# A change to a kernel

A Trainium2 kernel in Tile for eight cores. Each change is traced through the code before it is run; then its result is given, and at the end why.

## The inputs

From the reference program:

~~~python
kernel_name = 'mk_prb_d1_jaxref_r8_ab6775'
_drawn_inputs = setup_float32
def setup_float32(seed: int=0):
    np.random.seed(seed)
    _w = jnp.asarray
    def _L0_attn_setup():
        import jax, jax.numpy as jnp
        import numpy as np
        NUM_HEADS = 16
        PAD_ID = 0.0
        key = jax.random.key(0)
        ks = jax.random.split(key, 9)
        B, T, C = (2, 256, 128)
        x = jax.random.normal(ks[0], (B, T, C), dtype=jnp.float32)
        lim = (6.0 / (C + C)) ** 0.5
        def w(k):
            return jax.random.uniform(k, (C, C), dtype=jnp.float32, minval=-lim, maxval=lim)
        def b(k):
            return jax.random.uniform(k, (C,), dtype=jnp.float32)
        return {'x': x, 'wq_w': w(ks[1]), 'wq_b': b(ks[2]), 'wk_w': w(ks[3]), 'wk_b': b(ks[4]), 'wv_w': w(ks[5]), 'wv_b': b(ks[6]), 'wo_w': w(ks[7]), 'wo_b': b(ks[8])}
    _L0_attn_in = _L0_attn_setup()
    def _L0_ffn_setup():
        import jax, jax.numpy as jnp
        import numpy as np
        N_EXP = 8
        TOP_K = 2
        CAPACITY_FACTOR = 1.25
        key = jax.random.key(0)
        ks = jax.random.split(key, 5)
        B, T, D = (4, 128, 128)
        H = 4 * D
        E = N_EXP
        x = jax.random.normal(ks[0], (B, T, D), jnp.float32)
        gate_w = jax.random.normal(ks[1], (D, E), jnp.float32) * 0.02
        c_fc = jax.random.normal(ks[2], (E, D, H), jnp.float32) * 0.02
        fc_bias = jnp.zeros((E, 1, H), jnp.float32)
        c_proj = jax.random.normal(ks[3], (E, H, D), jnp.float32) * 0.02
        proj_bias = jnp.zeros((E, 1, D), jnp.float32)
        return dict(x=x, gate_w=gate_w, c_fc=c_fc, fc_bias=fc_bias, c_proj=c_proj, proj_bias=proj_bias)
    _L0_ffn_in = _L0_ffn_setup()
    _d = {'L0_attn_x': _L0_attn_in['x'], 'L0_attn_wq_w': _L0_attn_in['wq_w'], 'L0_attn_wq_b': _L0_attn_in['wq_b'], 'L0_attn_wk_w': _L0_attn_in['wk_w'], 'L0_attn_wk_b': _L0_attn_in['wk_b'], 'L0_attn_wv_w': _L0_attn_in['wv_w'], 'L0_attn_wv_b': _L0_attn_in['wv_b'], 'L0_attn_wo_w': _L0_attn_in['wo_w'], 'L0_attn_wo_b': _L0_attn_in['wo_b'], 'L0_ffn_gate_w': _L0_ffn_in['gate_w'], 'L0_ffn_c_fc': _L0_ffn_in['c_fc'], 'L0_ffn_fc_bias': _L0_ffn_in['fc_bias'], 'L0_ffn_c_proj': _L0_ffn_in['c_proj'], 'L0_ffn_proj_bias': _L0_ffn_in['proj_bias']}
    _x0 = _d['L0_attn_x']
    _d['L0_attn_x'] = jax.random.normal(jax.random.fold_in(jax.random.key(0), 1), (8, 512, 128), dtype=_x0.dtype)
    del _x0
    return _d
def setup_float32(seed=0):
    import zlib
    import numpy as np
    out = dict(_drawn_inputs(seed))
    spreads = {'L0_ffn_fc_bias': (0.0, 0.625), 'L0_ffn_proj_bias': (0.0, 0.1)}
    factors = {'L0_attn_wk_b': 8.0}
    for name, (base, spread) in spreads.items():
        noise = np.random.default_rng([zlib.crc32(name.encode()), seed]).standard_normal(out[name].shape)
        drawn = base * np.exp(spread * noise) if base else spread * noise
        out[name] = jnp.asarray(drawn.astype(out[name].dtype))
    for name, factor in factors.items():
        out[name] = (out[name] * factor).astype(out[name].dtype)
    return out
def setup_inputs():
    return {k: jnp.asarray(v).astype(jnp.bfloat16) for k, v in setup_float32(0).items()}
~~~

## The kernel

This version passes the check below.

~~~python
from contextlib import ExitStack
import numpy as np
import concourse.bass as bass
import concourse.tile as tile
from concourse import mybir
from concourse.libnrt import (
    PhysicalAddress,
    get_dma_mask_from_physical,
    logical_to_physical_core_id,
)
F32 = mybir.dt.float32
BF = mybir.dt.bfloat16
U32 = mybir.dt.uint32
F16 = mybir.dt.float16
ALU = mybir.AluOpType
ACTF = mybir.ActivationFunctionType
AX = mybir.AxisListType
ET = mybir.EngineType
GROUPS = [list(range(8))]
ALL = ("core_a", "core_b", "hbm")
C0 = 192
HC = C0 // 2
NS = 8 * C0
def input_shard_spec():
    return {"L0_attn_x": (ALL, None, None)}
def b3(ap, shape, pat, **kw):
    return ap.rearrange(pat, **kw).to_broadcast(shape)
def kernel(tc, ins, outs):
    nc = tc.nc
    x = ins["L0_attn_x"]
    out = outs[0]
    CAP = 1280.0
    SCALE = 8 ** -0.5
    V_ = nc.vector
    G_ = nc.gpsimd
    A_ = nc.scalar
    T_ = nc.tensor
    lt = np.zeros((8, 8), np.float32)
    for p in range(8):
        lt[p, :p] = 1.0
    lt_dram = nc.inline_tensor(lt, name="lt_tab")
    yd = nc.dram_tensor("yd", [NS, 128], BF)
    with (
        tc.sbuf_pool(name="const", bufs=1) as cp,
        tc.sbuf_pool(name="work", bufs=1) as wp,
        tc.sbuf_pool(name="pp", bufs=5) as pp,
        tc.psum_pool(name="psS", bufs=2) as psS,
        tc.psum_pool(name="psV", bufs=1) as psV,
        tc.psum_pool(name="psM", bufs=1) as psM,
        tc.psum_pool(name="psG", bufs=2) as psG,
        tc.manual_schedule(),
        ExitStack() as stack,
    ):
        Y = wp.tile([HC, 16, 128], BF, name="Y")
        Yg = wp.tile([128, 2, 4, 128], BF, name="Yg")
        xgT = wp.tile([128, NS], BF, name="xgT")
        fin = [wp.tile([128, 256], BF, name=f"fin{h}") for h in range(2)]
        acc = wp.tile([128, 4, 128], F32, name="acc")
        NG = 13
        units = [("x", n) for n in range(NG)] + [("g", e) for e in range(8)] + [("x", n) for n in range(NG, 32)]
        live = {}
        hs = {}
        pvs = {}
        def pre_unit(u):
            if u >= len(units):
                return
            kind, n = units[u]
            S = psS.tile([128, 4, 256], F32, name="S", tag="S")
            live[u] = [S, None]
            if kind == "x":
                j, g, kt = n // 8, n % 8 // 4, n % 4
                for i in range(2):
                    if j < 2:
                        q_ = QM[:, :, 128 * j:128 * (j + 1)]
                    else:
                        q_ = QM[:, :, 256:512].rearrange("c i (b p) -> c i b p", p=128)[:, :, :, 64 * (j - 2):64 * (j - 1)]
                    T_.matmul(S[:, 2 * i:2 * i + 2, :].rearrange("p a b -> p (a b)"),
                              lhsT=KM[2 * g + i][:, 128 * kt:128 * (kt + 1)], rhs=q_, start=True, stop=True)
            else:
                for t in range(4):
                    T_.matmul(S[:, t, 0:C0], lhsT=W1[:, n, t:512:4], rhs=xgT[:, C0 * n:C0 * (n + 1)],
                              start=True, stop=True)
        def act_unit(u):
            kind, n = units[u]
            S = live[u][0]
            if kind == "x":
                P = pp.tile([128, 8, 128], BF, name="P", tag="P")
                A_.activation(P[:].rearrange("p h q -> p (h q)"), S[:].rearrange("p a b -> p (a b)"), ACTF.Exp, scale=SCALE)
            else:
                P = pp.tile([128, 4, C0], BF, name="H", tag="H")
                A_.activation(P[:], S[:, :, 0:C0], ACTF.Gelu)
            live[u][1] = P
        def post_unit(u):
            kind, n = units[u]
            P = live.pop(u)[1]
            if kind == "x":
                j, g, kt = n // 8, n % 8 // 4, n % 4
                if n % 8 == 0:
                    pvs[j] = psV.tile([128, 16, 9], F32, name="pv", tag="pv")
                for i in range(8):
                    h = 8 * g + i
                    T_.matmul(pvs[j][:, h, :], lhsT=P[:, i, :], rhs=V[:, kt, h, :],
                              start=(n % 8 == 0 and i == 0), stop=(kt == 3), skip_group_check=True)
            else:
                hs[n] = P
        def y_half(q):
            n, hf = q // 2, q % 2
            if q % 4 == 0:
                pvs["y"] = psG.tile([HC, 4, 128], F32, name="y", tag="g")
            y = pvs["y"]
            for t in range(4):
                T_.matmul(y[:, q % 4, :], lhsT=hs[n][:, t, HC * hf:HC * (hf + 1)], rhs=W2[:, n, t, :],
                          start=(t == 0), stop=(t == 3))
            if q % 4 == 3:
                e2 = n // 2
                V_.tensor_tensor(Y[:, 4 * e2:4 * e2 + 4, :].rearrange("p (e f) d -> p e f d", f=2),
                                 y[:].rearrange("p (e f) d -> p e f d", f=2),
                                 b3(pb[:, 2 * e2:2 * e2 + 2, :], [HC, 2, 2, 128], "p e (o d) -> p e o d", o=1), op=ALU.add)
                nc.sync.dma_start(out=yd[4 * HC * e2:4 * HC * (e2 + 1), :].rearrange("(c p) d -> p c d", p=HC),
                                  in_=Y[:, 4 * e2:4 * e2 + 4, :])
        ot = {}
        def fin1(j, half=2):
            pv = pvs[j]
            if half != 1:
                ot[j] = wp.tile([128, 16, 8], BF, name=f"o{j}")
            sl = [slice(0, 8), slice(8, 16), slice(0, 16)][half]
            n = sl.stop - sl.start
            rec = wp.tile([128, 16], F32, name=f"rec{j}{half}")
            V_.reciprocal(rec[:, sl], pv[:, sl, 8])
            V_.tensor_tensor(ot[j][:, sl, :], pv[:, sl, 0:8], b3(rec[:, sl], [128, n, 8], "p (h o) -> p h o", o=1), op=ALU.mult)
        def fin2(j):
            pso = psM.tile([128, 128], BF, name="pso", tag="m")
            T_.transpose(pso[:], ot[j][:].rearrange("p h d -> p (h d)"), ident[:])
            oT = wp.tile([128, 128], BF, name=f"oT{j}")
            V_.tensor_scalar(oT[:], pso[:], colsT[:, 1:2], None, op0=ALU.add)
            ot[j] = oT
        def fin3(j):
            psa = psM.tile([128, 256], F32, name="psa", tag="m")
            if j < 2:
                T_.matmul(psa[:, 0:128], lhsT=ot[j][:], rhs=WT[:, 3, :], start=True, stop=True)
                V_.tensor_tensor(acc[:, j, :], acc[:, j, :], psa[:, 0:128], op=ALU.add)
            else:
                sl = slice(64 * (j - 2), 64 * (j - 1))
                for b in range(2):
                    T_.matmul(psa[sl, 128 * b:128 * (b + 1)], lhsT=ot[j][:, 64 * b:64 * (b + 1)], rhs=WT[:, 3, :],
                              start=True, stop=True)
                V_.tensor_tensor(fin[1][sl, :], acc[sl, 2:4, :].rearrange("p j d -> p (j d)"), psa[sl, :], op=ALU.add)
        eps = cp.tile([128, 1], F32, name="eps")
        V_.memset(eps[:], 1e-5)
        ones = cp.tile([128, 128], BF, name="ones")
        V_.memset(ones[:], 1.0)
        eps4 = cp.tile([128, 4], F32, name="eps4")
        V_.memset(eps4[:], 1e-5)
        mhalf = cp.tile([128, 4], F32, name="mhalf")
        V_.memset(mhalf[:], -0.5)
        scr = cp.tile([128, 1], F32, name="scr")
        A_.activation(scr[:], eps[:], ACTF.Exp)
        KM = [wp.tile([128, 512], BF, name=f"KM{r}") for r in range(4)]
        QM = wp.tile([128, 4, 512], BF, name="QM")
        V_.memset(KM[0][:], 0.0)
        V_.memset(KM[1][:], 0.0)
        outbuf = [cp.tile([128, 8, 256], BF, name=f"outbuf{h}") for h in range(2)]
        V_.memset(outbuf[0][:], 0.0)
        ones1 = cp.tile([1, 128], F32, name="ones1")
        V_.memset(ones1[:], 1.0)
        ident = cp.tile([128, 128], BF, name="ident")
        G_.memset(ident[:], 0.0)
        G_.affine_select(out=ident[:], in_=ident[:], compare_op=ALU.not_equal, fill=1.0, base=0,
                         pattern=[[-1, 128]], channel_multiplier=1)
        hm = cp.tile([128, 16], F32, name="hm")
        G_.memset(hm[:], 1.0)
        G_.affine_select(out=hm[:], in_=hm[:], compare_op=ALU.is_ge, fill=0.0, base=0,
                         pattern=[[-8, 16]], channel_multiplier=1)
        G_.affine_select(out=hm[:], in_=hm[:], compare_op=ALU.is_ge, fill=0.0, base=7,
                         pattern=[[8, 16]], channel_multiplier=-1)
        hm4 = cp.tile([128, 4], F32, name="hm4")
        V_.tensor_reduce(hm4[:], hm[:].rearrange("p (r i) -> p i r", i=4), axis=AX.X, op=ALU.add)
        hx = cp.tile([128, 4, 128], BF, name="hx")
        G_.tensor_copy(hx[:], b3(hm4[:], [128, 4, 128], "p (h o) -> p h o", o=1))
        X = cp.tile([128, 4, 128], BF, name="X")
        nc.sync.dma_start(out=X[:], in_=x[:, :, :].rearrange("a (p j) c -> p (a j) c", j=4))
        W4 = [cp.tile([128, 128], BF, name=f"W4{i}") for i in range(4)]
        colb = cp.tile([128, 2], BF, name="colb")
        gw = cp.tile([128, 8], BF, name="gw")
        nc.sync.dma_start(out=W4[0][:], in_=ins["L0_attn_wq_w"][:, :])
        nc.sync.dma_start(out=W4[1][:], in_=ins["L0_attn_wk_w"][:, :])
        nc.sync.dma_start(out=colb[:, 0:1], in_=ins["L0_attn_wq_b"][:].rearrange("(c o) -> c o", o=1))
        nc.sync.dma_start(out=W4[2][:], in_=ins["L0_attn_wv_w"][:, :])
        nc.sync.dma_start(out=gw[:], in_=ins["L0_ffn_gate_w"][:, :])
        nc.sync.dma_start(out=W4[3][:], in_=ins["L0_attn_wo_w"][:, :])
        nc.sync.dma_start(out=colb[:, 1:2], in_=ins["L0_attn_wv_b"][:].rearrange("(c o) -> c o", o=1))
        W1 = cp.tile([128, 8, 512], BF, name="W1")
        W1b = cp.tile([128, 8, 512], BF, name="W1b")
        nc.sync.dma_start(out=W1[127:128, :, :], in_=ins["L0_ffn_fc_bias"][:, :, :].rearrange("e o h -> o e h"))
        for h in range(2):
            sl = slice(4 * h, 4 * h + 4)
            nc.sync.dma_start(out=W1[0:127, sl, :], in_=ins["L0_ffn_c_fc"][sl, 0:127, :].rearrange("e d h -> d e h"))
            nc.sync.dma_start(out=W1b[0:127, sl, :],
                              in_=ins["L0_ffn_c_fc"][sl, 127:128, :].rearrange("e o h -> o e h").broadcast_to([127, 4, 512]))
        px = psS.tile([128, 2, 512], F32, name="px", tag="S")
        pst = psV.tile([128, 4, 128], BF, name="pst", tag="pv")
        pK = psG.tile([128, 512], F32, name="pK", tag="g")
        psw = psG.tile([128, 4, 128], BF, name="psw", tag="g")
        pA = psM.tile([128, 128], F32, name="pA", tag="m")
        st = wp.tile([128, 4, 6], F32, name="st")
        mv = wp.tile([128, 4, 2], F32, name="mv")
        rstd = wp.tile([128, 4], F32, name="rstd")
        ve = wp.tile([128, 4], F32, name="ve")
        xn = wp.tile([128, 4, 128], BF, name="xn")
        xT = wp.tile([128, 512], BF, name="xT")
        xnT = wp.tile([128, 512], BF, name="xnT")
        qT = wp.tile([128, 512], BF, name="qT")
        colsT = cp.tile([128, 2], F32, name="colsT")
        WT = cp.tile([128, 4, 128], BF, name="WT")
        S48 = [128, 4, 8]
        S248 = [128, 2, 4, 8]
        pre = wp.tile(S248, F32, name="pre")
        psg = px[:, 1, 0:40].rearrange("p (j e) -> p j e", e=8)
        def rpow(a, b):
            G_.tensor_tensor(ve[:, a:b], mv[:, a:b, 1], eps4[:, a:b], op=ALU.add)
            G_.tensor_tensor(rstd[:, a:b], ve[:, a:b], mhalf[:, a:b], op=ALU.pow)
        def warmup(n, o=pK):
            for _ in range(n):
                T_.matmul(o[:, 0:128], lhsT=ones[:], rhs=ones[:], start=True, stop=True)
        def qmask(i, a, b):
            V_.tensor_scalar(QM[:, i, a:b], qT[:, a:b], hm4[:, i:i + 1], None, op0=ALU.mult)
        def kmask(r):
            G_.tensor_copy(KM[r][32 * r:32 * r + 32, :], kb[32 * r:32 * r + 32, :])
        def norm(j, eng=V_):
            eng.tensor_scalar(xn[:, j, :], X[:, j, :], mv[:, j, 0:1], rstd[:, j:j + 1],
                              op0=ALU.subtract, op1=ALU.mult)
            if j < 3:
                T_.transpose(pst[:, j, :], xn[:, j, :], ident[:])
        warmup(17)
        for j in range(4):
            T_.matmul(px[:, 0, 128 * j:128 * (j + 1)], lhsT=X[:, j, :], rhs=ident[:], start=True, stop=True)
        for i in range(2):
            T_.transpose(psw[:, i, :], W4[i][:], ident[:])
        warmup(8)
        V_.bn_stats(st[:, 0, :], X[:, 0, :])
        V_.bn_aggr(mv[:, 0, :], st[:, 0, :])
        rpow(0, 1)
        A_.copy(WT[:, 0:2, :], psw[:, 0:2, :])
        for j in range(1, 4):
            V_.bn_stats(st[:, j, :], X[:, j, :])
        for j in range(1, 4):
            V_.bn_aggr(mv[:, j, :], st[:, j, :])
        rpow(1, 4)
        norm(0)
        T_.transpose(psw[:, 2, :], W4[2][:], ident[:])
        warmup(2)
        A_.copy(xT[:], px[:, 0, :])
        V_.tensor_copy(colsT[:, 0:1], colb[:, 0:1])
        V_.tensor_copy(xnT[:, 0:128], pst[:, 0, :])
        T_.matmul(pK[:, 0:128], lhsT=WT[:, 1, :], rhs=xnT[:, 0:128], start=True, stop=True)
        T_.matmul(pA[:], lhsT=WT[:, 0, :], rhs=xnT[:, 0:128], start=True, stop=True)
        for j in range(4):
            T_.matmul(psg[:, j, :], lhsT=xT[:, 128 * j:128 * (j + 1)], rhs=gw[:], start=True, stop=True)
        T_.matmul(psg[:, 4, :], lhsT=ones[:], rhs=gw[:], start=True, stop=True)
        for r in range(2):
            A_.copy(KM[r][32 * r:32 * r + 32, 0:128], pK[32 * r:32 * r + 32, 0:128])
        A_.copy(WT[:, 2, :], psw[:, 2, :])
        V_.memset(pre[:, :, 0, :], 0.0)
        norm(1)
        V_.tensor_scalar(qT[:, 0:128], pA[:], colsT[:, 0:1], None, op0=ALU.add)
        norm(2)
        norm(3, G_)
        T_.transpose(pst[:, 3, :], xn[:, 3, :], ident[:])
        V_.tensor_tensor(QM[:, :, 0:128], b3(qT[:, 0:128], [128, 4, 128], "p (o q) -> p o q", o=1), hx[:], op=ALU.mult)
        pre_unit(0)
        lg = wp.tile(S48, F32, name="lg")
        V_.tensor_copy(lg[:], psg[:, 4:5, :].to_broadcast(S48))
        V_.tensor_copy(xnT[:, 128:512], pst[:, 1:4, :].rearrange("p a b -> p (a b)"))
        T_.matmul(pK[:, 128:512], lhsT=WT[:, 1, :], rhs=xnT[:, 128:512], start=True, stop=True)
        km = wp.tile([128, 4], F32, name="km")
        V = wp.tile([128, 4, 16, 9], BF, name="V")
        V_.tensor_tensor(km[:], X[:, :, 0], mv[:, :, 0], op=ALU.not_equal)
        V_.tensor_tensor(lg[:], lg[:], mv[:, :, 0:1].to_broadcast(S48), op=ALU.mult)
        V_.tensor_tensor(lg[:], psg[:, 0:4, :], lg[:], op=ALU.subtract)
        for r in range(2):
            V_.tensor_copy(KM[r][32 * r:32 * r + 32, 128:256], pK[32 * r:32 * r + 32, 128:256])
        warmup(8, pA)
        pre_unit(1)
        T_.transpose(psw[:, 3, :], W4[3][:], ident[:])
        kb = wp.tile([128, 512], BF, name="kb")
        V_.tensor_copy(kb[:], pK[:])
        for r in range(2):
            V_.tensor_copy(KM[r][32 * r:32 * r + 32, 256:512], kb[32 * r:32 * r + 32, 256:512])
        V_.tensor_copy(WT[:, 3, :], psw[:, 3, :])
        V_.tensor_copy(V[:, :, :, 8], b3(km[:], [128, 4, 16], "p (j o) -> p j o", o=1))
        psv = psG.tile([128, 4, 128], F32, name="psv", tag="g")
        for j in range(4):
            T_.matmul(psv[:, j, :], lhsT=xnT[:, 128 * j:128 * (j + 1)], rhs=WT[:, 2, :], start=True, stop=True)
        def vcols():
            V_.tensor_scalar(V[:, 0, :, 0:8], psv[:, 0, :].rearrange("p (h d) -> p h d", d=8),
                             km[:, 0:1], None, op0=ALU.mult)
            V_.tensor_tensor(V[:, 1:4, :, 0:8], psv[:, 1:4, :].rearrange("p j (h d) -> p j h d", d=8),
                             b3(km[:, 1:4], [128, 3, 16, 8], "p (j h d) -> p j h d", h=1, d=1), op=ALU.mult)
        def route_q():
            psq = psM.tile([128, 384], F32, name="psq", tag="m")
            T_.matmul(psq[:], lhsT=WT[:, 0, :], rhs=xnT[:, 128:512], start=True, stop=True)
            V_.tensor_scalar(qT[:, 128:512], psq[:], colsT[:, 0:1], None, op0=ALU.add)
        upper = cp.tile([128, 128], BF, name="upper")
        G_.affine_select(out=upper[:], in_=ones[:], compare_op=ALU.is_gt, fill=0.0, base=0,
                         pattern=[[1, 128]], channel_multiplier=-1)
        iota8 = cp.tile([128, 8], F32, name="iota8")
        G_.iota(iota8[:], pattern=[[1, 8]], base=0, channel_multiplier=0, allow_small_or_imprecise_dtypes=True)
        rowno = cp.tile([128, C0], F16, name="rowno")
        G_.iota(rowno[:], pattern=[[1, C0]], base=1, channel_multiplier=0, allow_small_or_imprecise_dtypes=True)
        bo = cp.tile([128, 128], BF, name="bo")
        nc.sync.dma_start(out=bo[:], in_=ins["L0_attn_wo_b"][:].rearrange("(o c) -> o c", o=1).broadcast_to([128, 128]))
        W2 = cp.tile([128, 8, 4, 128], BF, name="W2")
        nc.sync.dma_start(out=W2[:], in_=ins["L0_ffn_c_proj"][:, :, :].rearrange("e (p t) d -> p e t d", t=4))
        pb = cp.tile([HC, 8, 128], BF, name="pb")
        nc.sync.dma_start(out=pb[:], in_=ins["L0_ffn_proj_bias"][:, :, :].rearrange("e o d -> o e d").broadcast_to([HC, 8, 128]))
        pid = nc.sync.partition_id()
        ltm = cp.tile([128, 8], F32, name="ltm")
        nc.sync.dma_start(out=ltm[:], in_=lt_dram[bass.ds(pid, 1), :].broadcast_to([128, 8]))
        m8 = wp.tile([128, 4, 8], F32, name="m8")
        i8 = wp.tile([128, 4, 8], U32, name="i8")
        i8f = wp.tile([128, 2, 4], F32, name="i8f")
        oh = wp.tile(S248, F32, name="oh")
        tot = wp.tile([128, 2, 8], BF, name="tot")
        lower = wp.tile([128, 2, 8], F32, name="lower")
        mine = wp.tile([1, 16], F32, name="mine")
        slot = wp.tile([128, 2, 4], F32, name="slot")
        vk = wp.tile([128, 2, 4], F32, name="vk")
        gidx = wp.tile([128, 2, 4], U32, name="gidx")
        xs = wp.tile([128, 4, 128], BF, name="xs")
        G = wp.tile([128, 4, NS], BF, name="G")
        ohs = wp.tile(S48, F32, name="ohs")
        rsel = wp.tile(S48, F32, name="rsel")
        every = wp.tile([1, 8, 16], F32, name="every")
        dl = wp.tile([128, 4], F32, name="dl")
        ed = wp.tile([128, 4], F32, name="ed")
        wk = wp.tile([128, 2, 4], F32, name="wk")
        wf = wp.tile([128, 2, 4], F32, name="wf")
        for r in (2, 3):
            G_.memset(KM[r][:], 0.0)
        def w1_bias(t):
            sl = slice(2 * t, 2 * t + 2)
            G_.tensor_tensor(W1[0:127, sl, :], W1[0:127, sl, :], W1b[0:127, sl, :], op=ALU.subtract)
        G_.tensor_copy(xs[:], xn[:])
        G_.memset(xs[:, :, 127:128], 1.0)
        kmask(2)
        kmask(3)
        w1_bias(0)
        w1_bias(1)
        G_.memset(outbuf[1][:], 0.0)
        w1_bias(2)
        w1_bias(3)
        def route_a():
            vcols()
            for j in range(4):
                V_.max(m8[:, j, :], lg[:, j, :])
            V_.tensor_tensor(dl[:], m8[:, :, 1], m8[:, :, 0], op=ALU.subtract)
            V_.tensor_tensor(dl[:], dl[:], rstd[:], op=ALU.mult)
            for j in range(4):
                V_.max_index(i8[:, j, :], m8[:, j, :], lg[:, j, :])
            V_.tensor_copy(i8f[:].rearrange("p k j -> p j k"), i8[:, :, 0:2])
            V_.tensor_tensor(oh[:], b3(iota8[:], S248, "p (a b e) -> p a b e", a=1, b=1),
                             b3(i8f[:], S248, "p k (j o) -> p k j o", o=1), op=ALU.is_equal)
            V_.tensor_copy(pre[:, :, 1, :], oh[:, :, 0, :])
            V_.tensor_tensor(pre[:, :, 2, :], oh[:, :, 0, :], oh[:, :, 1, :], op=ALU.add)
            V_.tensor_tensor(pre[:, :, 3, :], pre[:, :, 2, :], oh[:, :, 2, :], op=ALU.add)
            V_.tensor_tensor(tot[:], pre[:, :, 3, :], oh[:, :, 3, :], op=ALU.add)
        def route_b():
            psc = psM.tile([128, 2, 16], F32, name="psc", tag="m")
            T_.matmul(psc[:, 0, :], lhsT=upper[:], rhs=tot[:].rearrange("p k e -> p (k e)"), start=True, stop=True)
            T_.matmul(psc[:, 1, :], lhsT=ones[:], rhs=tot[:].rearrange("p k e -> p (k e)"), start=True, stop=True)
            V_.tensor_copy(lower[:], psc[:, 0, :].rearrange("p (k e) -> p k e", k=2))
            V_.tensor_copy(mine[:], psc[0:1, 1, :])
            V_.tensor_tensor(pre[:], pre[:], b3(lower[:], S248, "p k (o e) -> p k o e", o=1), op=ALU.add)
            qmask(0, 128, 256)
            a48 = wp.tile(S48, F32, name="a48")
            V_.tensor_tensor(a48[:], pre[:, 0], pre[:, 1], op=ALU.add)
            V_.tensor_tensor(ohs[:], oh[:, 0], oh[:, 1], op=ALU.add)
            qmask(1, 128, 256)
            V_.scalar_tensor_tensor(rsel[:], a48[:], 1.0, ohs[:], op0=ALU.add, op1=ALU.mult)
            qmask(2, 128, 256)
            qmask(3, 128, 256)
        def route_c():
            tmp2 = wp.tile(S248, F32, name="tmp2")
            V_.tensor_tensor(tmp2[:], oh[:], b3(rsel[:], S248, "p (o j) e -> p o j e", o=1), op=ALU.mult)
            V_.tensor_reduce(vk[:], tmp2[:], axis=AX.X, op=ALU.add)
            V_.scalar_tensor_tensor(slot[:], i8f[:], float(C0), vk[:], op0=ALU.mult, op1=ALU.add)
            V_.tensor_scalar(vk[:], vk[:], float(C0), None, op0=ALU.is_le)
            V_.scalar_tensor_tensor(gidx[:], slot[:], 1.0, vk[:], op0=ALU.subtract, op1=ALU.mult)
        def hot(t, js=range(4)):
            for j in js:
                for e in (2 * t, 2 * t + 1):
                    V_.tensor_scalar(G[:, j, C0 * e:C0 * (e + 1)], rowno[:], rsel[:, j, e:e + 1], None, op0=ALU.is_equal)
        def moe_in(t, js):
            n = 2 * C0
            for j in js:
                if j == 0:
                    pvs["xg"] = psG.tile([128, n], F32, name=f"psxg{t}", tag="g")
                T_.matmul(pvs["xg"][:], lhsT=xs[:, j, :], rhs=G[:, j, n * t:n * (t + 1)], start=(j == 0), stop=(j == 3))
                if j == 3:
                    V_.tensor_copy(xgT[:, n * t:n * (t + 1)], pvs["xg"][:])
        def exchange(cc):
            inc = cc.remote_dma_broadcast_einops(every[:], mine[:], remote_sem=cc.sems[3], repeat="R p f -> S p R f")
            cc.wait_inc(cc.sems[3], inc, acquire=[every[:]])
            G_.tensor_tensor(acc[:], X[:], b3(bo[:], [128, 4, 128], "p (o c) -> p o c", o=1), op=ALU.add)
        def weights_a():
            A_.activation(ed[:], dl[:], ACTF.Exp)
        def weights_b():
            V_.tensor_scalar(wk[:, 1, :], ed[:], 1.0, None, op0=ALU.add)
            V_.reciprocal(wk[:, 0, :], wk[:, 1, :])
            V_.tensor_tensor(wk[:, 1, :], wk[:, 0, :], ed[:], op=ALU.mult)
            pse = psM.tile([128, 8, 16], F32, name="pse", tag="m")
            T_.matmul(pse[:].rearrange("p r e -> p (r e)"), lhsT=ones1[:], rhs=every[:].rearrange("p r e -> p (r e)"),
                      start=True, stop=True)
            cnt = wp.tile([128, 8, 16], F32, name="cnt")
            V_.tensor_tensor(cnt[:], pse[:], b3(ltm[:], [128, 8, 16], "p (r o) -> p r o", o=1), op=ALU.mult)
            base = wp.tile([128, 2, 8], F32, name="base")
            V_.tensor_reduce(base[:].rearrange("p k e -> p (k e)"), cnt[:].rearrange("p r e -> p e r"), axis=AX.X, op=ALU.add)
            tot1 = wp.tile([128, 8], F32, name="tot1")
            V_.tensor_reduce(tot1[:], pse[:, :, 0:8].rearrange("p r e -> p e r"), axis=AX.X, op=ALU.add)
            V_.tensor_tensor(base[:, 1, :], base[:, 1, :], tot1[:], op=ALU.add)
            V_.tensor_tensor(pre[:], pre[:], b3(base[:], S248, "p k (o e) -> p k o e", o=1), op=ALU.add)
            keep = wp.tile(S248, F32, name="keep")
            V_.tensor_scalar(keep[:], pre[:], CAP, None, op0=ALU.is_lt)
            V_.tensor_tensor(keep[:], keep[:], oh[:], op=ALU.mult)
            V_.tensor_reduce(wf[:], keep[:], axis=AX.X, op=ALU.add)
            V_.tensor_tensor(wf[:], wf[:], wk[:], op=ALU.mult)
            V_.tensor_tensor(wf[:], wf[:], vk[:], op=ALU.mult)
        def gather():
            for j in range(4):
                for k in range(2):
                    G_.indirect_dma_start(Yg[:, k, j, :], None, yd[:, :],
                                          bass.IndirectOffsetOnAxis(gidx[:, k, j:j + 1], 0))
        def combine(j, last):
            V_.scalar_tensor_tensor(acc[:, j, :], Yg[:, 0, j, :], wf[:, 0, j:j + 1], acc[:, j, :], op0=ALU.mult, op1=ALU.add)
            o_ = fin[j // 2][:, 128 * (j % 2):128 * (j % 2 + 1)] if last else acc[:, j, :]
            V_.scalar_tensor_tensor(o_, Yg[:, 1, j, :], wf[:, 1, j:j + 1], acc[:, j, :], op0=ALU.mult, op1=ALU.add)
        def ship(h):
            b = min(h, 1)
            sl = [slice(0, 128), slice(0, 64), slice(64, 128)][h]
            for arm in tc.SwitchCoreId([ET.Pool], n=256):
                r = arm.logical % 8
                src = logical_to_physical_core_id(arm.logical, arm.node_id_4, trn_type="TRN2")
                dst = logical_to_physical_core_id(arm.logical - r, arm.node_id_4, trn_type="TRN2")
                pa = PhysicalAddress.from_phys(dst)
                cc.remote_dma(outbuf[b][sl, r, :], fin[b][sl, :], remote_sem=cc.sems[h], pid=pa.pnc,
                              routing_id=arm.pa.rid, dma_engine_mask=get_dma_mask_from_physical(src, dst))
                if r == 0:
                    n = 0
                    for rr in range(8):
                        s2 = logical_to_physical_core_id(arm.logical + rr, arm.node_id_4, trn_type="TRN2")
                        n += bin(get_dma_mask_from_physical(s2, dst)).count("1")
                    cc.wait_inc(cc.sems[h], n, acquire=[outbuf[b][sl, :, :]])
            ov = out[:, :, :].rearrange("r (p q) c -> p r (q c)", p=128)
            nc.sync.dma_start(out=ov[sl, :, 256 * b:256 * (b + 1)], in_=outbuf[b][sl, :, :])
        route_a()
        cc = stack.enter_context(tc.collective(replica_groups=GROUPS, sems=4,
                                               shared_outs=[every[:], outbuf[0][:], outbuf[1][:]]))
        xu = {n: u for u, (k, n) in enumerate(units) if k == "x"}
        gu = {n: u for u, (k, n) in enumerate(units) if k == "g"}
        hooks = {}
        def at(u, f, *a):
            hooks.setdefault(u, []).append((f, a))
        at(1, route_q)
        at(3, route_b)
        at(4, lambda: V_.tensor_copy(colsT[:, 1:2], colb[:, 1:2]))
        at(4, exchange, cc)
        at(5, hot, 0)
        at(6, hot, 1, (0, 1))
        at(7, fin1, 0)
        at(7, moe_in, 0, (0,))
        at(8, hot, 1, (2, 3))
        at(8, moe_in, 0, (1,))
        at(9, moe_in, 0, (2, 3))
        at(9, hot, 2)
        at(10, moe_in, 1, (0, 1))
        at(11, moe_in, 1, (2, 3))
        at(11, hot, 3, (0, 1))
        at(12, moe_in, 2, range(4))
        at(12, hot, 3, (2, 3))
        at(14, moe_in, 3, (0, 1))
        at(15, moe_in, 3, (2, 3))
        at(15, lambda: [qmask(i, 256, 512) for i in range(4)])
        at(13, fin2, 0)
        at(14, fin3, 0)
        at(6, weights_a)
        at(gu[2], route_c)
        at(xu[15], fin1, 1)
        at(xu[15] + 2, fin2, 1)
        at(xu[15] + 3, fin3, 1)
        at(xu[23], fin1, 2)
        at(xu[23] + 2, fin2, 2)
        at(xu[15] + 4, weights_b)
        last = len(units) - 1
        at(last - 5, combine, 0, True)
        at(last - 4, combine, 1, True)
        at(last - 4, ship, 0)
        at(last - 3, fin1, 3, 0)
        at(last - 3, combine, 2, False)
        at(last - 2, combine, 3, False)
        at(last - 2, fin3, 2)
        at(last - 1, ship, 1)
        q = 0
        for u, n in enumerate((0, 0, 1, 1, 2, 2, 2, 4, 2, 1, 1)):
            for _ in range(n):
                at(gu[0] + u, y_half, q)
                q += 1
        at(gu[7] + 3, gather)
        for u in range(len(units)):
            act_unit(u)
            pre_unit(u + 2)
            post_unit(u)
            for f, a_ in hooks.get(u, []):
                f(*a_)
        fin1(3, 1)
        fin2(3)
        fin3(3)
        ship(2)
~~~

## The check

Each version is built for the chip and then run in the instruction-level simulator with its race detector on. The run must end, and the outputs must be finite and agree with the reference within bounds. A version can fail by a data race, a semaphore race, a deadlock, NaN or inf, wrong values, a read of memory that it has not written, or a refusal by the build. The simulator fills memory that was never written with NaN and refuses most reads of bytes that still belong to an earlier tile. Tile gives a tile its slot at its first write; tiles of one tag take their slots in the order in which the code first writes them, while other ready work may be reordered; a deadlock over slots is found when the kernel is built. The race detector takes semaphore waits and drains, with what follows from them, as order. Queue order serves between TensorE's matmuls and transposes, except in the row-tile case below; on another engine it does not order a compute instruction's write after an earlier compute instruction's read, whatever the distance. It also counts as data races, when nothing orders them, two engines on one PSUM bank and 32-partition quadrant, reads included; two matmuls from different row tiles of one tiling mode into one bank and quadrant; and two Pool instructions in which different Q7 cores both read or both write the same 16 partitions, the cores being counted from each operand's start partition. A wait on an engine's compute instruction covers its earlier compute instructions. Most reads of SBUF or PSUM bytes last written under another tensor's name are refused, padding included.

## Change 1, to the kernel above

~~~diff
--- before.py
+++ after.py
@@ -31,6 +31,7 @@
     out = outs[0]
     CAP = 1280.0
     SCALE = 8 ** -0.5
+    LIM = (80.0 / SCALE) ** 2 / 128
     V_ = nc.vector
     G_ = nc.gpsimd
     A_ = nc.scalar
@@ -85,7 +86,8 @@
             S = live[u][0]
             if kind == "x":
                 P = pp.tile([128, 8, 128], BF, name="P", tag="P")
-                A_.activation(P[:].rearrange("p h q -> p (h q)"), S[:].rearrange("p a b -> p (a b)"), ACTF.Exp, scale=SCALE)
+                A_.activation(P[:].rearrange("p h q -> p (h q)"), S[:].rearrange("p a b -> p (a b)"), ACTF.Exp,
+                              scale=(sc0 if n < 8 else sc1)[:])
             else:
                 P = pp.tile([128, 4, C0], BF, name="H", tag="H")
                 A_.activation(P[:], S[:, :, 0:C0], ACTF.Gelu)
@@ -115,7 +117,7 @@
                 e2 = n // 2
                 V_.tensor_tensor(Y[:, 4 * e2:4 * e2 + 4, :].rearrange("p (e f) d -> p e f d", f=2),
                                  y[:].rearrange("p (e f) d -> p e f d", f=2),
-                                 b3(pb[:, 2 * e2:2 * e2 + 2, :], [HC, 2, 2, 128], "p e (o d) -> p e o d", o=1), op=ALU.add)
+                                 b3(pb[0:HC, 2 * e2:2 * e2 + 2, :], [HC, 2, 2, 128], "p e (o d) -> p e o d", o=1), op=ALU.add)
                 nc.sync.dma_start(out=yd[4 * HC * e2:4 * HC * (e2 + 1), :].rearrange("(c p) d -> p c d", p=HC),
                                   in_=Y[:, 4 * e2:4 * e2 + 4, :])
         ot = {}
@@ -144,7 +146,8 @@
                 for b in range(2):
                     T_.matmul(psa[sl, 128 * b:128 * (b + 1)], lhsT=ot[j][:, 64 * b:64 * (b + 1)], rhs=WT[:, 3, :],
                               start=True, stop=True)
-                V_.tensor_tensor(fin[1][sl, :], acc[sl, 2:4, :].rearrange("p j d -> p (j d)"), psa[sl, :], op=ALU.add)
+                V_.scalar_tensor_tensor(fin[1][sl, :], psa[sl, :], good[sl, :], acc[sl, 2:4, :].rearrange("p j d -> p (j d)"),
+                                        op0=ALU.mult, op1=ALU.add)
         eps = cp.tile([128, 1], F32, name="eps")
         V_.memset(eps[:], 1e-5)
         ones = cp.tile([128, 128], BF, name="ones")
@@ -161,8 +164,10 @@
         V_.memset(KM[1][:], 0.0)
         outbuf = [cp.tile([128, 8, 256], BF, name=f"outbuf{h}") for h in range(2)]
         V_.memset(outbuf[0][:], 0.0)
-        ones1 = cp.tile([1, 128], F32, name="ones1")
-        V_.memset(ones1[:], 1.0)
+        onesf = cp.tile([128, 128], F32, name="onesf")
+        V_.memset(onesf[:], 1.0)
+        good = cp.tile([128, 1], F32, name="good")
+        V_.memset(good[:], 1.0)
         ident = cp.tile([128, 128], BF, name="ident")
         G_.memset(ident[:], 0.0)
         G_.affine_select(out=ident[:], in_=ident[:], compare_op=ALU.not_equal, fill=1.0, base=0,
@@ -215,6 +220,13 @@
         S48 = [128, 4, 8]
         S248 = [128, 2, 4, 8]
         pre = wp.tile(S248, F32, name="pre")
+        rsum = wp.tile([128, 16], F32, name="rsum")
+        hmR = wp.tile([128, 16], BF, name="hmR")
+        sq = wp.tile([128, 512], BF, name="sq")
+        junk = wp.tile([128, 64], F32, name="junk")
+        viol = wp.tile([128, 2], F32, name="viol")
+        sc0 = wp.tile([128, 1], F32, name="sc0")
+        sc1 = wp.tile([128, 1], F32, name="sc1")
         psg = px[:, 1, 0:40].rearrange("p (j e) -> p j e", e=8)
         def rpow(a, b):
             G_.tensor_tensor(ve[:, a:b], mv[:, a:b, 1], eps4[:, a:b], op=ALU.add)
@@ -246,14 +258,17 @@
         for j in range(1, 4):
             V_.bn_aggr(mv[:, j, :], st[:, j, :])
         rpow(1, 4)
+        T_.matmul(px[:, 1, 128:256], lhsT=WT[:, 1, :], rhs=WT[:, 1, :], start=True, stop=True)
         norm(0)
         T_.transpose(psw[:, 2, :], W4[2][:], ident[:])
         warmup(2)
-        A_.copy(xT[:], px[:, 0, :])
         V_.tensor_copy(colsT[:, 0:1], colb[:, 0:1])
+        V_.tensor_reduce(rsum[:], px[:, 1, 128:256].rearrange("p (h d) -> p h d", d=8), axis=AX.X, op=ALU.add,
+                         apply_absolute_value=True)
         V_.tensor_copy(xnT[:, 0:128], pst[:, 0, :])
         T_.matmul(pK[:, 0:128], lhsT=WT[:, 1, :], rhs=xnT[:, 0:128], start=True, stop=True)
         T_.matmul(pA[:], lhsT=WT[:, 0, :], rhs=xnT[:, 0:128], start=True, stop=True)
+        A_.copy(xT[:], px[:, 0, :])
         for j in range(4):
             T_.matmul(psg[:, j, :], lhsT=xT[:, 128 * j:128 * (j + 1)], rhs=gw[:], start=True, stop=True)
         T_.matmul(psg[:, 4, :], lhsT=ones[:], rhs=gw[:], start=True, stop=True)
@@ -261,13 +276,18 @@
             A_.copy(KM[r][32 * r:32 * r + 32, 0:128], pK[32 * r:32 * r + 32, 0:128])
         A_.copy(WT[:, 2, :], psw[:, 2, :])
         V_.memset(pre[:, :, 0, :], 0.0)
+        V_.tensor_tensor(hmR[:], rsum[:], hm[:], op=ALU.mult)
         norm(1)
         V_.tensor_scalar(qT[:, 0:128], pA[:], colsT[:, 0:1], None, op0=ALU.add)
+        A_.activation(sq[:, 0:128], qT[:, 0:128], ACTF.Square)
         norm(2)
         norm(3, G_)
         T_.transpose(pst[:, 3, :], xn[:, 3, :], ident[:])
         V_.tensor_tensor(QM[:, :, 0:128], b3(qT[:, 0:128], [128, 4, 128], "p (o q) -> p o q", o=1), hx[:], op=ALU.mult)
+        T_.matmul(px[:, 1, 64:80], lhsT=sq[:, 0:128], rhs=hmR[:], start=True, stop=True)
+        V_.tensor_scalar(junk[:, 0:16], px[:, 1, 64:80], LIM, 0.0, op0=ALU.is_gt, op1=ALU.add, accum_out=viol[:, 0:1])
         pre_unit(0)
+        T_.matmul(px[:, 1, 80:81], lhsT=onesf[:], rhs=viol[:, 0:1], start=True, stop=True)
         lg = wp.tile(S48, F32, name="lg")
         V_.tensor_copy(lg[:], psg[:, 4:5, :].to_broadcast(S48))
         V_.tensor_copy(xnT[:, 128:512], pst[:, 1:4, :].rearrange("p a b -> p (a b)"))
@@ -275,6 +295,7 @@
         km = wp.tile([128, 4], F32, name="km")
         V = wp.tile([128, 4, 16, 9], BF, name="V")
         V_.tensor_tensor(km[:], X[:, :, 0], mv[:, :, 0], op=ALU.not_equal)
+        V_.tensor_scalar(sc0[:], px[:, 1, 80:81], 0.5, SCALE, op0=ALU.is_lt, op1=ALU.mult)
         V_.tensor_tensor(lg[:], lg[:], mv[:, :, 0:1].to_broadcast(S48), op=ALU.mult)
         V_.tensor_tensor(lg[:], psg[:, 0:4, :], lg[:], op=ALU.subtract)
         for r in range(2):
@@ -311,8 +332,8 @@
         nc.sync.dma_start(out=bo[:], in_=ins["L0_attn_wo_b"][:].rearrange("(o c) -> o c", o=1).broadcast_to([128, 128]))
         W2 = cp.tile([128, 8, 4, 128], BF, name="W2")
         nc.sync.dma_start(out=W2[:], in_=ins["L0_ffn_c_proj"][:, :, :].rearrange("e (p t) d -> p e t d", t=4))
-        pb = cp.tile([HC, 8, 128], BF, name="pb")
-        nc.sync.dma_start(out=pb[:], in_=ins["L0_ffn_proj_bias"][:, :, :].rearrange("e o d -> o e d").broadcast_to([HC, 8, 128]))
+        pb = cp.tile([128, 8, 128], BF, name="pb")
+        nc.sync.dma_start(out=pb[:], in_=ins["L0_ffn_proj_bias"][:, :, :].rearrange("e o d -> o e d").broadcast_to([128, 8, 128]))
         pid = nc.sync.partition_id()
         ltm = cp.tile([128, 8], F32, name="ltm")
         nc.sync.dma_start(out=ltm[:], in_=lt_dram[bass.ds(pid, 1), :].broadcast_to([128, 8]))
@@ -322,7 +343,8 @@
         oh = wp.tile(S248, F32, name="oh")
         tot = wp.tile([128, 2, 8], BF, name="tot")
         lower = wp.tile([128, 2, 8], F32, name="lower")
-        mine = wp.tile([1, 16], F32, name="mine")
+        mine = wp.tile([1, 18], F32, name="mine")
+        V_.memset(mine[:, 17:18], 0.0)
         slot = wp.tile([128, 2, 4], F32, name="slot")
         vk = wp.tile([128, 2, 4], F32, name="vk")
         gidx = wp.tile([128, 2, 4], U32, name="gidx")
@@ -330,7 +352,11 @@
         G = wp.tile([128, 4, NS], BF, name="G")
         ohs = wp.tile(S48, F32, name="ohs")
         rsel = wp.tile(S48, F32, name="rsel")
-        every = wp.tile([1, 8, 16], F32, name="every")
+        keep = wp.tile(S248, F32, name="keep")
+        over = wp.tile([1, 8, 9], F32, name="over")
+        nbad = wp.tile([1, 1], F32, name="nbad")
+        bad = wp.tile([1, 1], U32, name="bad")
+        every = wp.tile([1, 8, 18], F32, name="every")
         dl = wp.tile([128, 4], F32, name="dl")
         ed = wp.tile([128, 4], F32, name="ed")
         wk = wp.tile([128, 2, 4], F32, name="wk")
@@ -369,7 +395,7 @@
             T_.matmul(psc[:, 0, :], lhsT=upper[:], rhs=tot[:].rearrange("p k e -> p (k e)"), start=True, stop=True)
             T_.matmul(psc[:, 1, :], lhsT=ones[:], rhs=tot[:].rearrange("p k e -> p (k e)"), start=True, stop=True)
             V_.tensor_copy(lower[:], psc[:, 0, :].rearrange("p (k e) -> p k e", k=2))
-            V_.tensor_copy(mine[:], psc[0:1, 1, :])
+            V_.tensor_copy(mine[:].rearrange("p (k e) -> p k e", k=2)[:, :, 0:8], psc[0:1, 1, :].rearrange("p (k e) -> p k e", k=2))
             V_.tensor_tensor(pre[:], pre[:], b3(lower[:], S248, "p k (o e) -> p k o e", o=1), op=ALU.add)
             qmask(0, 128, 256)
             a48 = wp.tile(S48, F32, name="a48")
@@ -378,7 +404,17 @@
             qmask(1, 128, 256)
             V_.scalar_tensor_tensor(rsel[:], a48[:], 1.0, ohs[:], op0=ALU.add, op1=ALU.mult)
             qmask(2, 128, 256)
+            V_.tensor_tensor(sq[:, 128:512], qT[:, 128:512], qT[:, 128:512], op=ALU.mult)
             qmask(3, 128, 256)
+            pz = psM.tile([128, 64], F32, name="pz", tag="m")
+            for j in range(3):
+                T_.matmul(pz[:, 16 * j:16 * (j + 1)], lhsT=sq[:, 128 * (j + 1):128 * (j + 2)], rhs=hmR[:], start=True, stop=True)
+            V_.tensor_copy(colsT[:, 1:2], colb[:, 1:2])
+            V_.tensor_scalar(junk[:, 16:64], pz[:, 0:48], LIM, viol[:, 0:1], op0=ALU.is_gt, op1=ALU.add, accum_out=viol[:, 1:2])
+            T_.matmul(pz[:, 48:49], lhsT=onesf[:], rhs=viol[:, 1:2], start=True, stop=True)
+            hot(0, (0,))
+            V_.tensor_scalar(sc1[:], pz[:, 48:49], 0.5, SCALE, op0=ALU.is_lt, op1=ALU.mult)
+            V_.tensor_scalar(mine[:, 8:9], pz[0:1, 48:49], 1000.0, None, op0=ALU.mult)
         def route_c():
             tmp2 = wp.tile(S248, F32, name="tmp2")
             V_.tensor_tensor(tmp2[:], oh[:], b3(rsel[:], S248, "p (o j) e -> p o j e", o=1), op=ALU.mult)
@@ -408,23 +444,94 @@
             V_.tensor_scalar(wk[:, 1, :], ed[:], 1.0, None, op0=ALU.add)
             V_.reciprocal(wk[:, 0, :], wk[:, 1, :])
             V_.tensor_tensor(wk[:, 1, :], wk[:, 0, :], ed[:], op=ALU.mult)
-            pse = psM.tile([128, 8, 16], F32, name="pse", tag="m")
-            T_.matmul(pse[:].rearrange("p r e -> p (r e)"), lhsT=ones1[:], rhs=every[:].rearrange("p r e -> p (r e)"),
+            pse = psM.tile([128, 8, 18], F32, name="pse", tag="m")
+            T_.matmul(pse[:].rearrange("p r e -> p (r e)"), lhsT=onesf[0:1, :], rhs=every[:].rearrange("p r e -> p (r e)"),
                       start=True, stop=True)
-            cnt = wp.tile([128, 8, 16], F32, name="cnt")
-            V_.tensor_tensor(cnt[:], pse[:], b3(ltm[:], [128, 8, 16], "p (r o) -> p r o", o=1), op=ALU.mult)
-            base = wp.tile([128, 2, 8], F32, name="base")
-            V_.tensor_reduce(base[:].rearrange("p k e -> p (k e)"), cnt[:].rearrange("p r e -> p e r"), axis=AX.X, op=ALU.add)
+            cnt = wp.tile([128, 8, 18], F32, name="cnt")
+            V_.tensor_tensor(cnt[:], pse[:], b3(ltm[:], [128, 8, 18], "p (r o) -> p r o", o=1), op=ALU.mult)
+            base9 = wp.tile([128, 2, 9], F32, name="base")
+            base = base9[:, :, 0:8]
+            V_.tensor_reduce(base9[:].rearrange("p k e -> p (k e)"), cnt[:].rearrange("p r e -> p e r"), axis=AX.X, op=ALU.add)
             tot1 = wp.tile([128, 8], F32, name="tot1")
             V_.tensor_reduce(tot1[:], pse[:, :, 0:8].rearrange("p r e -> p e r"), axis=AX.X, op=ALU.add)
-            V_.tensor_tensor(base[:, 1, :], base[:, 1, :], tot1[:], op=ALU.add)
-            V_.tensor_tensor(pre[:], pre[:], b3(base[:], S248, "p k (o e) -> p k o e", o=1), op=ALU.add)
-            keep = wp.tile(S248, F32, name="keep")
+            V_.tensor_tensor(base9[:, 1, 0:8], base9[:, 1, 0:8], tot1[:], op=ALU.add)
+            V_.tensor_tensor(pre[:], pre[:], b3(base, S248, "p k (o e) -> p k o e", o=1), op=ALU.add)
             V_.tensor_scalar(keep[:], pre[:], CAP, None, op0=ALU.is_lt)
             V_.tensor_tensor(keep[:], keep[:], oh[:], op=ALU.mult)
             V_.tensor_reduce(wf[:], keep[:], axis=AX.X, op=ALU.add)
             V_.tensor_tensor(wf[:], wf[:], wk[:], op=ALU.mult)
             V_.tensor_tensor(wf[:], wf[:], vk[:], op=ALU.mult)
+        def check():
+            V_.tensor_tensor(over[:], every[:, :, 0:9], every[:, :, 9:18], op=ALU.add)
+            V_.tensor_scalar(over[:], over[:], C0 + 0.5, 0.0, op0=ALU.is_gt, op1=ALU.add, accum_out=nbad[:])
+            V_.tensor_scalar(bad[:], nbad[:], 0.5, None, op0=ALU.is_gt)
+        def fallback():
+            flag = nc.values_load(bad[0:1, 0:1], min_val=0, max_val=1)
+            with tc.If(flag == 1):
+                wt = wp.tile(S48, F32, name="wt")
+                for k in range(2):
+                    V_.tensor_tensor(keep[:, k], keep[:, k], b3(wk[:, k, :], S48, "p (j o) -> p j o", o=1), op=ALU.mult)
+                V_.tensor_tensor(wt[:], keep[:, 0], keep[:, 1], op=ALU.add)
+                V_.memset(wf[:], 0.0)
+                V_.memset(good[:], 0.0)
+                V_.tensor_tensor(acc[:], X[:], b3(bo[:], [128, 4, 128], "p (o c) -> p o c", o=1), op=ALU.add)
+                pen = wp.tile([128, 4], F32, name="pen")
+                V_.tensor_scalar(pen[:], km[:], 1.0, 1e30, op0=ALU.subtract, op1=ALU.mult)
+                D = wp.tile([128, 4, 128], BF, name="D")
+                for j in range(4):
+                    V_.tensor_scalar(D[:, j, :], ident[:], pen[:, j:j + 1], None, op0=ALU.mult)
+                pT = psG.tile([128, 4, 128], BF, name="pT", tag="g")
+                for j in range(4):
+                    T_.transpose(pT[:, j, :], xs[:, j, :], ident[:])
+                xsT = wp.tile([128, 512], BF, name="xsT")
+                V_.tensor_copy(xsT[:], pT[:].rearrange("p j t -> p (j t)"))
+                with tc.For_i(0, 4, 1) as j:
+                    o = wp.tile([128, 16, 8], BF, name="os")
+                    for h in range(16):
+                        r, i = h // 4, h % 4
+                        S = psG.tile([128, 512], F32, name="Sg", tag="g")
+                        s_ = S[:]
+                        T_.matmul(s_, lhsT=QM[:, i, bass.ds(j * 128, 128)], rhs=KM[r][:], start=True, stop=False)
+                        T_.matmul(s_, lhsT=ones[:], rhs=D[:].rearrange("p j t -> p (j t)"), start=False, stop=True)
+                        m = wp.tile([128, 2], F32, name="ms")
+                        den = wp.tile([128, 1], F32, name="dens")
+                        V_.tensor_reduce(m[:, 0:1], s_, axis=AX.X, op=ALU.max)
+                        V_.tensor_scalar(m[:, 1:2], m[:, 0:1], -SCALE, None, op0=ALU.mult)
+                        P = wp.tile([128, 512], BF, name="Ps")
+                        A_.activation(P[:], s_, ACTF.Exp, bias=m[:, 1:2], scale=SCALE, accum_out=den[:])
+                        pP = psG.tile([128, 4, 128], BF, name="pP", tag="g")
+                        for kt in range(4):
+                            T_.transpose(pP[:, kt, :], P[:, 128 * kt:128 * (kt + 1)], ident[:])
+                        PT = wp.tile([128, 4, 128], BF, name="PTs")
+                        V_.tensor_copy(PT[:], pP[:])
+                        po = psM.tile([128, 8], F32, name="po", tag="m")
+                        for kt in range(4):
+                            T_.matmul(po[:], lhsT=PT[:, kt, :], rhs=V[:, kt, h, 0:8], start=(kt == 0), stop=(kt == 3))
+                        V_.reciprocal(den[:], den[:])
+                        V_.tensor_scalar(o[:, h, :], po[:], den[:], None, op0=ALU.mult)
+                    pso = psM.tile([128, 128], BF, name="pso", tag="m")
+                    T_.transpose(pso[:], o[:].rearrange("p h d -> p (h d)"), ident[:])
+                    oT = wp.tile([128, 128], BF, name="oTs")
+                    V_.tensor_scalar(oT[:], pso[:], colsT[:, 1:2], None, op0=ALU.add)
+                    psa = psM.tile([128, 128], F32, name="psa", tag="m")
+                    T_.matmul(psa[:], lhsT=oT[:], rhs=WT[:, 3, :], start=True, stop=True)
+                    aj = acc[:, bass.ds(j, 1), :].rearrange("p o d -> p (o d)")
+                    V_.tensor_tensor(aj, aj, psa[:], op=ALU.add)
+                with tc.For_i(0, 8, 1) as e:
+                    H = wp.tile([128, 4, 512], BF, name="Hs")
+                    for t in range(4):
+                        S = psG.tile([128, 512], F32, name="Sg", tag="g")
+                        T_.matmul(S[:], lhsT=W1[:, bass.ds(e, 1), t:512:4].rearrange("p o h -> p (o h)"), rhs=xsT[:],
+                                  start=True, stop=True)
+                        A_.activation(H[:, t, :], S[:], ACTF.Gelu)
+                    for j in range(4):
+                        py = psG.tile([128, 128], F32, name="py", tag="g")
+                        for t in range(4):
+                            T_.matmul(py[:], lhsT=H[:, t, 128 * j:128 * (j + 1)],
+                                      rhs=W2[:, bass.ds(e, 1), t, :].rearrange("p o d -> p (o d)"), start=(t == 0), stop=(t == 3))
+                        yt = wp.tile([128, 128], F32, name="yt")
+                        V_.tensor_tensor(yt[:], py[:], pb[:, bass.ds(e, 1), :].rearrange("p o d -> p (o d)"), op=ALU.add)
+                        V_.scalar_tensor_tensor(acc[:, j, :], yt[:], wt[:, j, bass.ds(e, 1)], acc[:, j, :], op0=ALU.mult, op1=ALU.add)
         def gather():
             for j in range(4):
                 for k in range(2):
@@ -462,9 +569,8 @@
             hooks.setdefault(u, []).append((f, a))
         at(1, route_q)
         at(3, route_b)
-        at(4, lambda: V_.tensor_copy(colsT[:, 1:2], colb[:, 1:2]))
         at(4, exchange, cc)
-        at(5, hot, 0)
+        at(5, hot, 0, (1, 2, 3))
         at(6, hot, 1, (0, 1))
         at(7, fin1, 0)
         at(7, moe_in, 0, (0,))
@@ -490,6 +596,8 @@
         at(xu[23], fin1, 2)
         at(xu[23] + 2, fin2, 2)
         at(xu[15] + 4, weights_b)
+        at(xu[15] + 4, check)
+        at(xu[15] + 6, fallback)
         last = len(units) - 1
         at(last - 5, combine, 0, True)
         at(last - 4, combine, 1, True)
~~~

### Trace

1. Hunks in the diff's order.
- `LIM` is a Python float: (80·2.828)²/128 = 400.
- Exp takes `scale=(sc0 if n < 8 else sc1)[:]`.
- `pb` grows to 128 partitions and is read as `pb[0:HC, ...]`.
- `fin3` for j≥2 becomes `(psa * good) + acc`.
- `ones1` becomes `onesf [128,128]`, and `good` is new.
- New tiles are `rsum, hmR, sq, junk, viol, sc0, sc1`.
- `px` bank 1 gains columns 128:256, 64:80 and 80:81, and the `xT` copy moves down.
- `mine` and `every` go from 16 to 18 columns.
- `route_b` gains `pz` (tag m), the `colsT` copy and `hot(0,(0,))`.
- `weights_b` is widened. `check` comes at u=27 and `fallback` at u=29.

2. Who writes `sc0` and `sc1` before their readers? `sc0` is written by `V_.tensor_scalar(sc0[:], px[:, 1, 80:81], ...)` before the unit loop. Units n=0..7 at u=0..7 read it. `sc1` is written in `route_b`, hook u=3. Its first reader is n=8 at u=8, a middle one is n=13 at u=21, and the last is n=31 at u=39. A [128,1] fp32 scale is a legal pointer operand for an ACTIVATE.

3. `px` bank 1. The Gram matmul writes columns 128:256 (512 B), `psg` takes 0:40, and the bound takes 64:80 and 80. All lie in one 2 KiB bank and none overlap. Does a later `start=True` spoil earlier sums? The Trainium skill's PSUM page says `first_mm` clears bits and not data. Each of these is a single start/stop matmul, so nothing open is lost. VectorE reads `px` while TensorE writes the same bank elsewhere. Both sit in one tile, so Tile's bank tracking puts waits between them. ScalarE's `xT` copy reads bank 0.

4. Slots of tag S, two slots of two banks each: `px` takes slot 0 and S of `pre_unit(0)` takes slot 1. `pre_unit(1)` needs slot 0. The last readers of `px` are `sc0` and `lg[:] = psg - lg`, both written before `pre_unit(1)`. Their producers (`viol[:,0:1]` matmul, `sq` from ACT, `qT` from `pA`) do not depend on S1. No cycle arises.

5. The moved `xT` copy. PE order is: Gram (waits for the `WT[:,0:2]` copy), transposes, pK, pA, then `psg`, which needs `xT`. ACT order is: WT copy, `xT`, KM copies, WT 2, `sq`. `rsum` on VectorE needs only the Gram product. `xnT` follows it and feeds pK. Each queue moves forward without a circle.

6. Values of the guard. `WT[:,1]` holds wk transposed, so the product is W Wᵀ. `rsum` sums |G| over each head's 8 columns, and `hm` keeps the row's own head. The sum of q²·rowsum bounds the squared length of Wₕᵀq. With the squared length of xn at most 128, the scaled score stays below 80 when the sum is at most 400. On this draw, wk entries have variance 0.153²/3 ≈ 0.0078. The diagonal is then about 1, a row sum about 1.5, q² about 1.3, and eight of them about 16. Tails near 80 stay far below 400. So `viol` is 0, both scales equal SCALE, and `mine[:,8]` is 0.

7. Accumulator form: `junk[:,0:16]` takes 16 columns and `junk[:,16:64]` takes 48 from `pz[:,0:48]`. Does op1=add with an accumulator change meaning if scalar2 is added per element or once? With zero comparisons and scalar2 of 0.0 or `viol`=0, both readings give 0. Outputs are fp32, so no low-precision accumulation appears. `rsum` is also fp32, and `hmR` in BF is a plain product. Pointer scalar `viol[:,0:1]` and output `viol[:,1:2]` are different bytes.

8. `pz` on tag m, one slot: `psq` (u=1) is read by `qT`. `psc` is read by `lower` and `mine`, both before the first write of `pz`. `pz` is last read by `mine[:, 8:9]`, and the next tag-m tile is `pso` at u=13. Matmul operands `sq[:,128:512]` come from `qT`, filled by `route_q` at u=1. fp32 `onesf` pairs with fp32 `viol`. `hot(0,(0,))` reads `rsel` written above it and `rowno`. Hook 5 does j=1,2,3, so j=0..3 are complete before `moe_in 0` at u=7. `colsT[:,1:2]` is read first at u=13.

9. Bytes of `mine`: the strided copy writes 0..7 and 9..16, `mine[:,8:9]` writes 8, and the memset writes 17. All 18 are written before `exchange` at u=4. `every [1,8,18]` has the matching trailing size. `pse` is 144 fp32, within a bank. `cnt` as "p e r" is [128,18,8] and reduces to 18 = 2·9. `base9[:,:,0:8]` are the first-choice counts and `base9[:,1,0:8]` the second. `tot1` still takes e=0..7, so the positions are unchanged.

10. `check`: `over` adds columns 0:9 and 9:18, giving both choices per expert and core, plus the violation flag. Mean load is 512·2/8 = 128, with a spread near 11 plus some from unequal gate columns. The threshold is 192.5. If a core did exceed it, the passing version would drop rows. The flag is therefore expected to be 0 on every core. `bad` is U32 0, within min and max, and `nbad` and `bad` are written before `values_load` two units later.

11. Slots at the fallback, u=29. The psS slots hold S for u=30 and 31, already written, and pv holds j=2. The branch uses neither pool. Tag g: the last y ends at u=23 (0+0+1+1+2+2+2+4+2+1+1 = 16 halves). Tag m: `pse` is last read by `tot1` at u=27. Inside, S and pP alternate over two g slots, and po, pso, psa follow each other in m. One body trip: h=0 takes S in one slot and pP in the other. h=1's S waits for the exp of h=0, with no circle. The bufs=1 work tiles are read out before their next first write. For e: S is released by Gelu, and py by `yt`.

12. Is every operand in the branch legal? `s_` is [128,512] fp32, one bank. QM with `bass.ds(j*128,128)` and `KM[r]` are BF [128,128] and [128,512]. `W1[:, ds(e,1), t:512:4]` has 128 columns. Its `rearrange` merges only a dim of size 1. `wt[:, j, bass.ds(e,1)]` is a [128,1] fp32 pointer at a register offset. The Trainium skill does not say anything against it. GpSimd touches no PSUM. `ones`ᵀ·D adds `pen` per key column and the group closes with stop=True.

13. After the branch: `good` is 1 from its early memset, and `wf` and `acc` are unchanged when it is skipped. `fin3(2)` at u=37 uses `psa` as its only PSUM tensor, with `good[sl,:]` on the same partitions. Its result equals the old sum. `pb` on 128 partitions is fully loaded, and y reads 96 of them.

14. Space: new tiles are W-sized at most (Hs 4 KiB, others about 1 KiB, `onesf` 512 B). G at 12 KiB and W1, W1b and W2 at 8 KiB each leave the whole well below 208 KiB.

15. Weighing: no certain fault was found. The riskiest new access is the set of columns added to `px` bank 1 next to the slot handover, closed by `sc0` being written before `pre_unit(1)`. What remains open is the builder's handling of the nested If with loops under manual scheduling, and of the register-offset scalar. The forecast is that the version passes.

Verdict before the run: it passes the check (chance of passing: 80 in 100).

### Result

The version passed the check.

## Why change 1 passed

A near version deadlocked:

~~~text
concourse.bass_interp.DeadlockException: Deadlock detected!
Tile S_1027 (needed by I-992, BassTileConditionalBlock from kernel.py::470) is waiting for a slot of tag 'S' (without tag= or offset=, a tile's tag is its name) of pool 'psS' (bufs=2); all of that tag's slots are held by S_954, S_967.
If the tiles on a line above must be live at the same time, raise bufs= for their tag or give some of them another tag.
Core 0, ins I-1456, InstActivation from kernel.py::89 deadlocked waiting for instruction I-992, BassTileConditionalBlock from kernel.py::470 to start in instruction I-1456
[cut]
~~~

From that version to this one (the hunks that bear on the fault; one other is left out):

~~~diff
--- before.py
+++ after.py
@@ -490,6 +490,6 @@
                     for h in range(16):
                         r, i = h // 4, h % 4
-                        S = psS.tile([128, 4, 256], F32, name="S", tag="S")
-                        s_ = S[:, 0:2, :].rearrange("p a b -> p (a b)")
+                        S = psG.tile([128, 512], F32, name="Sg", tag="g")
+                        s_ = S[:]
                         T_.matmul(s_, lhsT=QM[:, i, bass.ds(j * 128, 128)], rhs=KM[r][:], start=True, stop=False)
                         T_.matmul(s_, lhsT=ones[:], rhs=D[:].rearrange("p j t -> p (j t)"), start=False, stop=True)
@@ -520,12 +520,9 @@
                 with tc.For_i(0, 8, 1) as e:
                     H = wp.tile([128, 4, 512], BF, name="Hs")
-                    for t2 in range(2):
-                        S = psS.tile([128, 4, 256], F32, name="S", tag="S")
-                        for t in range(2):
-                            T_.matmul(S[:, 2 * t:2 * t + 2, :].rearrange("p a b -> p (a b)"),
-                                      lhsT=W1[:, bass.ds(e, 1), 2 * t2 + t:512:4].rearrange("p o h -> p (o h)"), rhs=xsT[:],
-                                      start=True, stop=True)
-                        A_.activation(H[:, 2 * t2:2 * t2 + 2, :].rearrange("p a b -> p (a b)"),
-                                      S[:].rearrange("p a b -> p (a b)"), ACTF.Gelu)
+                    for t in range(4):
+                        S = psG.tile([128, 512], F32, name="Sg", tag="g")
+                        T_.matmul(S[:], lhsT=W1[:, bass.ds(e, 1), t:512:4].rearrange("p o h -> p (o h)"), rhs=xsT[:],
+                                  start=True, stop=True)
+                        A_.activation(H[:, t, :], S[:], ACTF.Gelu)
                     for j in range(4):
                         py = psG.tile([128, 128], F32, name="py", tag="g")
~~~

The weakest place is the PSUM slots inside `fallback`. Hook u=29 runs after `pre_unit(31)`, while units 30 and 31 still wait for `act_unit`. Their two `S` tiles fill tag `S` of `psS` (bufs=2), and both Exps are written after the `tc.If` block.

The near version took `psS.tile([128, 4, 256], F32, name="S", tag="S")` inside the branch, for attention and for the experts. The block (I-992) then needed a slot held by S_954 and S_967. An Exp written after the block (I-1456, the `A_.activation` of `act_unit`) waited for the block to start. The held tiles are likely those of units 30 and 31. The language description treats an If as one discrete unit, so those Exps cannot run inside it or release a slot halfway. The rule comes from that description and from the message. No program came out of the near version.

This version writes `S = psG.tile([128, 512], F32, name="Sg", tag="g")` in both loops. Tag `g` is free by then: the sixteenth `y_half` is at u=23, its `V_.tensor_tensor` into `Y` reads the tile out before the block, and no `g` tile is written after it. Tag `m` is free too, since `pse` is last read by `tot1` at u=27. Within the block each `g` tile is read out without needing a later one.

On a chip. No chip run of this version is shown, and a pass in the simulator leaves that open.

The trace in hindsight. The forecast was right, and step 11 decided it: it counts the live `S` tiles of units 30 and 31, notes "The branch uses neither pool", and finds tags g and m drained. Step 9 has one false phrase: "`base9[:,:,0:8]` are the first-choice counts". That slice holds both choices; the first is `base9[:, 0, 0:8]`. The verdict does not depend on it. Step 15 names `px` bank 1 as the riskiest access, whereas the near version broke at the slots of step 11. Its open doubts about loops inside the If and the register-offset scalar rested on unseen builder behaviour; the result settles that both build. Whether the branch computes right values when taken is not run if, as steps 6 and 10 estimate, the flag is 0.

To carry over. When a conditional block is inserted into a software-pipelined loop, list the tiles written before it and read only after it. Where `tc.manual_schedule()` keeps their readers behind the block, the block must not ask for a slot of a tag whose slots those tiles all hold.
